# A change to a kernel

A Trainium2 kernel in raw Bass. Each change is traced through the code before it is run; then its result is given, and at the end why.

## The inputs

From the reference program:

~~~python
kernel_name = 'mk_decoder_postln_d1_seqx_r8_d9b96c'
~~~

The reference program's inputs, by name, type and shape:

~~~text
x: float32 [1, 1024, 128]
ctx_1024: float32 [1, 6404, 128]
L0_attn_U: float32 [128, 32]
L0_xattn_Wq: float32 [128, 128]
L0_xattn_bq: float32 [128]
L0_xattn_Wk: float32 [128, 128]
L0_xattn_bk: float32 [128]
L0_xattn_Wv: float32 [128, 128]
L0_xattn_bv: float32 [128]
L0_xattn_Wo: float32 [128, 128]
L0_xattn_bo: float32 [128]
L0_ffn_clip_x: float32 [1]
L0_ffn_clip_down: float32 [1]
L0_ffn_w_gate: float32 [352, 128]
L0_ffn_w_up: float32 [352, 128]
L0_ffn_w_down: float32 [128, 352]
~~~

## The kernel

This version passes the check below. Parts that the changes do not touch are left out, as marked.

~~~python
from contextlib import ExitStack
import concourse.bass as bass
from concourse import mybir
F32 = mybir.dt.float32
BF16 = mybir.dt.bfloat16
I32 = mybir.dt.int32
ALU = mybir.AluOpType
ACT = mybir.ActivationFunctionType
AX = mybir.AxisListType
P = 128
D = 128
R = 32
T = 1024
TQ = T // P
HQ = 512
S = 6404
NT = -(-S // P)
LAST = S - (NT - 1) * P
CT = 3
NC = NT // CT
CK = CT * P
H = 16
DH = D // H
G = 4
NG = H // G
KR = 96
BU = 3
BPC = CT * G // BU
NP = 8
VPC = 4
AHEAD = 5
DVE_ROWS = 5
PHASES = NG * (T // HQ)
LAST_UNITS = (CT - 1) * G + 1
LAST_BPC = LAST_UNITS // BU
BPP = (NC - 1) * BPC + LAST_BPC
BLOCKS = PHASES * BPP
I = 352
IT = -(-I // P)
ISPANS = [(P, 0, 2), (I - 2 * P, 2, 3)]
EPS = 1e-5
QMAX = 127.0
ROUND = 1.5 * 2.0 ** 23
SCORE_LIMIT = 60.0
SCALE = float(DH) ** -0.5
assert NT == NC * CT and 2 * BPC == NP and NC % 4 == 1 and LAST <= P // G
assert LAST_UNITS % BU == 0 and LAST_BPC == 3 and BLOCKS % NP == 0
def decoder_layer(nc, x, ctx_in, U, Wq, bq, Wk, bk, Wv, bv, Wo, bo, clip_x, clip_down,
                  w_gate, w_up, w_down, out, score_limit=SCORE_LIMIT):
    stack = ExitStack()
    with stack:
        def sb(name, shape, dt=F32):
            return stack.enter_context(nc.sbuf_tensor(name, shape, dt))
        def sem(name):
            return stack.enter_context(nc.semaphore(name))
        k_parts_dram = nc.dram_tensor("k_parts_dram", [NC, 3, P, CK], BF16, kind="Internal")
        q_parts_dram = nc.dram_tensor("q_parts_dram", [2, 3, P, HQ], BF16, kind="Internal")
        shift_dram = nc.dram_tensor("shift_dram", [2, NG, 3, G, HQ], BF16, kind="Internal")
        ps = stack.enter_context(nc.psum_tensor("ps", [P, 8, 512], F32))
        ACC = [6, 7]
        ident = sb("ident", [P, P])
        ident_bf = sb("ident_bf", [P, P], BF16)
        zeros_bf = sb("zeros_bf", [P, 512], BF16)
        ones_row = sb("ones_row", [1, P])
        two = sb("two", [P, 1])
        eps_col = sb("eps_col", [P, 1])
        round_col = sb("round_col", [P, 1])
        last_rows = sb("last_rows", [P, G])
        wq_sb = sb("wq_sb", [D, D])
        wk_sb = sb("wk_sb", [D, D])
        wq_turned = sb("wq_turned", [D, D])
        wk_turned = sb("wk_turned", [D, D])
# ... lines 73 to 87 left out
        attn_den = sb("attn_den", [P, TQ])
        attn_rden = sb("attn_rden", [P, TQ])
        o_t = sb("o_t", [P, T])
        stats = sb("stats", [P, TQ, 6])
        mean_var = sb("mean_var", [P, TQ, 2])
        rstd = sb("rstd", [P, TQ])
        shift = sb("shift", [P, TQ])
        res = sb("res", [P, TQ, D])
        x1 = sb("x1", [P, TQ, D])
        x1_bo = sb("x1_bo", [P, TQ, D])
        x2 = sb("x2", [P, TQ, D])
        ctx_nat = sb("ctx_nat", [P, 4, CT, D])
        ctx_t = sb("ctx_t", [P, 2, CK])
        kf = sb("kf", [P, 2, CK])
        bias_rows = sb("bias_rows", [2, D])
        bias_turned = sb("bias_turned", [2, D])
        k_parts = sb("k_parts", [P, 4, 3, CK], BF16)
        q_parts = sb("q_parts", [P, 2, 3, HQ], BF16)
        qf = sb("qf", [P, 2, HQ])
        qr = sb("qr", [P, 2, HQ])
        k_abs = sb("k_abs", [P, NC])
        q_abs = sb("q_abs", [P, 2])
        kq_max = sb("kq_max", [P, 3])
        bound = sb("bound", [1, D])
        flag = sb("flag", [1, 1], I32)
        v_all = sb("v_all", [P, NT, H, DH + 1])
        k_op = sb("k_op", [P, 2, G, CK], BF16)
        q_op = sb("q_op", [P, 2, G, HQ], BF16)
        v_op = sb("v_op", [P, 2, CT, G * (DH + 1)])
        probs = sb("probs", [P, NP, BU, 512])
        acc_sb = sb("acc_sb", [P, HQ])
        att_rden = sb("att_rden", [P, 4, G])
        att = sb("att", [P, 4, PHASES + 1, G, DH])
        row_max = sb("row_max", [P, 4, G])
        chunk_max = sb("chunk_max", [P, 4, G])
        shift_f = sb("shift_f", [16, 2, P])
        shift_parts = sb("shift_parts", [16, 3, P], BF16)
        w_gu = sb("w_gu", [P, 2, IT, D])
        w_dn = sb("w_dn", [P, I])
        w_gu_max = sb("w_gu_max", [P, 2, IT])
        w_gu_scale = sb("w_gu_scale", [P, 2, IT])
        w_gu_inv = sb("w_gu_inv", [P, 2, IT])
        w_dn_s = sb("w_dn_s", [P, 3])
        w_gu_q = sb("w_gu_q", [P, 2, IT, D], BF16)
        w_dn_q = sb("w_dn_q", [P, I], BF16)
        w_gu_t = sb("w_gu_t", [P, 2, I], BF16)
        w_dn_t = sb("w_dn_t", [P, IT, D], BF16)
        dn_diag = sb("dn_diag", [P, D])
        ones_sq = sb("ones_sq", [P, P])
        dn_bc = sb("dn_bc", [P, D])
        gmax = sb("gmax", [P, 8])
        gmax_row = sb("gmax_row", [1, 2])
        act_s = sb("act_s", [P, 8])
        gu_s = sb("gu_s", [P, 2, IT])
        xq_t = sb("xq_t", [P, T], BF16)
        probs_flat = probs.rearrange("p n u t -> p (n u t)")
        attn_e = probs_flat[:, (NP * BU * 512 - TQ * T):].rearrange("p (j t) -> p j t", j=TQ)
        kr = probs[:, 0].rearrange("p u t -> p (u t)").rearrange("p (k t) -> p k t", k=4)
        hq = k_parts.rearrange("p a b c -> p (a b c)")[:, 0:IT * T].rearrange("p (i t) -> p i t", i=IT)
        silu = attn_e[:, 0:IT, :]
        h_f = attn_e[:, IT:2 * IT, :]
        x2_t = attn_e[:, 2 * IT, :]
        x_loaded, u_loaded, w_loaded, ffn_w_loaded = (
            sem("x_loaded"), sem("u_loaded"), sem("w_loaded"), sem("ffn_w_loaded"))
        ctx_loaded = [sem(f"ctx_loaded{i}") for i in range(4)]
        w_turned, wo_loaded, x1_bo_ready = sem("w_turned"), sem("wo_loaded"), sem("x1_bo_ready")
        consts_ready, pe_consts_ready = sem("consts_ready"), sem("pe_consts_ready")
        dve_step, act_step, pool_step = sem("dve_step"), sem("act_step"), sem("pool_step")
        pe_setup, dve_setup, act_setup = sem("pe_setup"), sem("dve_setup"), sem("act_setup")
        dist_done, attn_e_ready, attn_o_done = sem("dist_done"), sem("attn_e_ready"), sem("attn_o_done")
        ctx_turned, ctx_t_ready = sem("ctx_turned"), sem("ctx_t_ready")
        k_projected, v_projected = sem("k_projected"), sem("v_projected")
        kf_ready, k_hi_ready, k_r_ready, k_mid_ready = (
            sem("kf_ready"), sem("k_hi_ready"), sem("k_r_ready"), sem("k_mid_ready"))
        k_parts_ready, v_ready, k_abs_ready = sem("k_parts_ready"), sem("v_ready"), sem("k_abs_ready")
        k_parts_written = [sem(f"k_parts_written{i}") for i in range(4)]
        q_parts_ready, q_parts_written = sem("q_parts_ready"), sem("q_parts_written")
        zero_shift_written, shift_written = sem("zero_shift_written"), sem("shift_written")
        flag_ready = sem("flag_ready")
        k_loaded = [sem("k_loaded0"), sem("k_loaded1")]
        q_loaded = [sem("q_loaded0"), sem("q_loaded1")]
        v_staged = sem("v_staged")
        scores_done, probs_ready, values_done = sem("scores_done"), sem("probs_ready"), sem("values_done")
        acc_copied, acc_turned, acc_free = sem("acc_copied"), sem("acc_turned"), sem("acc_free")
        g_k_loaded, g_q_loaded = sem("g_k_loaded"), sem("g_q_loaded")
        g_scores_done, g_max_taken = sem("g_scores_done"), sem("g_max_taken")
        g_turned, g_shift_step = sem("g_turned"), sem("g_shift_step")
        pe_tail, dve_tail, act_tail = sem("pe_tail"), sem("dve_tail"), sem("act_tail")
        out_written = sem("out_written")
        class Chain:
            def __init__(self, engine, semaphore):
                self.engine, self.semaphore, self.count = engine, semaphore, 0
            def step(self, instruction):
                self.count += 1
                instruction.then_inc(self.semaphore, 1)
                self.engine.wait_ge(self.semaphore, self.count)
        x_rows = x.rearrange("a (p j) d -> (a p) j d", j=TQ)
        out_rows = out.rearrange("a (p j) d -> (a p) j d", j=TQ)
        ctx_flat = ctx_in.rearrange("a s d -> (a s) d")
        ctx_rows = ctx_flat[0:(NT - 1) * P, :].rearrange("(p j) d -> p j d", j=NT - 1)
        def row_bc(ap):
            v = ap.rearrange("(a n) -> a n", a=1)
            return bass.AP(v.tensor, v.offset, [[0, P], [1, ap.shape[0]]])
        block = stack.enter_context(nc.Block())
        def load_k(sp, slot, chunk, group, signal, counter, count):
            src = k_parts_dram[chunk, 0, group, :].rearrange("(d k) t -> d (k t)", k=G)
            offsets = [sp.snap(src.offset + a * (P * CK)) for a in range(3)]
            sp.wait_ge(counter, count)
            for a in range(3):
                sp.dma_start(k_op[32 * a:32 * a + 24, slot, :, :].rearrange("p k t -> p (k t)"),
                             bass.AP(src.tensor, offsets[a], [[0, 3]] + [list(v) for v in src.ap])
                             ).then_inc(signal, 16)
        def load_q(sp, slot, half, group_rows, group, signal, counter=None, count=None):
            src = q_parts_dram[half, 0, group_rows, :].rearrange("(d k) t -> d (k t)", k=G)
            src = bass.AP(src.tensor, sp.snap(src.offset), [[P * HQ, 3]] + [list(v) for v in src.ap])
            if counter is not None:
                sp.wait_ge(counter, count)
            for a in range(3):
                sp.dma_start(q_op[32 * a:32 * a + 24, slot, :, :].rearrange("p k t -> p (k t)"),
                             src).then_inc(signal, 16)
            sp.dma_start(q_op[24:27, slot, :, :].rearrange("p k t -> p (k t)"),
                         shift_dram[half, group].rearrange("j k t -> j (k t)")).then_inc(signal, 16)
        def general_shift_sp(sp):
            with sp.Fori(0, 2) as half:
                with sp.Fori(0, NG) as g:
                    n = half * NG + g
                    load_q(sp, 0, half, bass.ds(g * 32, 32), g, g_q_loaded, g_turned, n + 1)
                    with sp.Fori(0, NC) as c:
                        load_k(sp, 1, c, bass.ds(g * 32, 32), g_k_loaded,
                               g_scores_done, n * (NC * G) + c * G + 1)
                    dst = shift_dram[half, g, 0, :, :]
# ... lines 219 to 223 left out
        def general_shift_dve(dve):
            with dve.Fori(0, 2 * NG) as n:
                dve.memset(row_max[:], -3.0e38).then_inc(g_max_taken, 1)
                with dve.Fori(0, NC) as c:
                    for k in range(G):
                        dve.wait_ge(g_scores_done, n * (NC * G) + c * G + (k + 2))
                        dve.wait_ge(g_max_taken, n * (2 * NC * G + 1) + c * (2 * G) + (2 * k + 1))
                        dve.tensor_reduce(chunk_max[:, :, k], ps[:, 0:4, 0:CK], AX.X, ALU.max
                                          ).then_inc(g_max_taken, 1)
                        dve.wait_ge(g_max_taken, n * (2 * NC * G + 1) + c * (2 * G) + (2 * k + 2))
# ... lines 234 to 249 left out
        def general_shift_pe(pe):
            pe.sem_inc(g_scores_done, 1)
            pe.sem_inc(g_turned, 1)
            with pe.Fori(0, 2 * NG) as n:
                with pe.Fori(0, NC) as c:
                    pe.wait_ge(g_q_loaded, 64 * n + 64)
                    pe.wait_ge(g_k_loaded, n * (48 * NC) + c * 48 + 48)
                    for k in range(G):
                        pe.wait_ge(g_max_taken, n * (2 * NC * G + 1) + c * (2 * G) + (2 * k + 1))
                        for j in range(4):
                            last = pe.matmul(ps[:, j, 0:CK], q_op[0:KR, 0, k, P * j:P * j + P],
                                             k_op[0:KR, 1, k, :], start=True, stop=True)
                        last.then_inc(g_scores_done, 1)
                pe.wait_ge(g_max_taken, n * (2 * NC * G + 1) + (2 * NC * G + 1))
# ... lines 264 to 266 left out
        def _(sp):
            sp.dma_start(x_nat[:], x_rows).then_inc(x_loaded, 16)
            def load_ctx(c0, k):
                sp.dma_start(ctx_nat[:, k % 4], ctx_rows[:, bass.ds((c0 + k) * CT, CT), :]
                             ).then_inc(ctx_loaded[k % 4], 16)
            def store_k(c0, k):
                sp.wait_ge(k_parts_ready, c0 + (k + 1))
                sp.dma_start(k_parts_dram[c0 + k].rearrange("a p t -> p a t"), k_parts[:, k % 4]
                             ).then_inc(k_parts_written[k % 4], 16)
            for k in range(4):
                load_ctx(0, k)
# ... lines 278 to 293 left out
            sp.dma_start(shift_dram[:].rearrange("a g j k t -> (a g) (j k t)"),
                         bass.AP(zeros_bf[0:8, :].tensor, zeros_bf[0:8, :].offset,
                                 [list(zeros_bf[0:8, :].ap[0]), [0, 3 * G], [1, HQ]])
                         ).then_inc(zero_shift_written, 16)
            sp.wait_ge(k_parts_written[0], 16)
            for a in range(3):
                src = k_parts_dram[0, a, 0:32, :].rearrange("(d k) t -> d (k t)", k=G)
                sp.dma_start(k_op[32 * a:32 * a + 24, 0, :, :].rearrange("p k t -> p (k t)"),
                             bass.AP(src.tensor, src.offset, [[0, 3]] + [list(v) for v in src.ap])
                             ).then_inc(k_loaded[0], 16)
            with sp.Fori(2, NC // 4) as r:
                c0 = r * 4
                for k in range(4):
                    sp.wait_ge(ctx_turned, c0 + (k - 3))
                    load_ctx(c0, k)
                    store_k(c0 - 8, k + 2)
            last = NC - 1
            sp.wait_ge(ctx_turned, last - 3)
            sp.dma_start(ctx_nat[:, 0, 0:CT - 1], ctx_rows[:, last * CT:last * CT + CT - 1, :]
                         ).then_inc(ctx_loaded[0], 16)
            tail = ctx_flat[S - P // G:S, :]
            sp.dma_start(ctx_nat[:, 0, CT - 1],
                         bass.AP(tail.tensor, tail.offset, [[0, G]] + [list(v) for v in tail.ap])
                         ).then_inc(ctx_loaded[0], 16)
            store_k(NC - 9, 2)
            for half in range(2):
                sp.wait_ge(q_parts_ready, half + 1)
                sp.dma_start(q_parts_dram[half].rearrange("a p t -> p a t"), q_parts[:, half]
                             ).then_inc(q_parts_written, 16)
            for c in range(NC - 6, NC - 4):
                store_k(c - c % 4, c % 4)
            sp.wait_ge(zero_shift_written, 16)
            sp.wait_ge(q_parts_written, 32)
            load_q(sp, 0, 0, slice(0, 32), 0, q_loaded[0])
            sp.wait_ge(k_parts_written[1], 16)
            load_k(sp, 1, 1, slice(0, 32), k_loaded[1], scores_done, AHEAD)
            for c in range(NC - 4, NC):
                store_k(c - c % 4, c % 4)
            def all_written():
                for slot in range(4):
                    sp.wait_ge(k_parts_written[slot], 16 * len(range(slot, NC, 4)))
            sp.wait_ge(flag_ready, 1)
            with sp.If(sp.value_load(flag[0:1, 0:1]) > 0):
                all_written()
                sp.wait_ge(k_loaded[1], 48)
                general_shift_sp(sp)
                sp.wait_ge(shift_written, 48 * 2 * NG)
                load_q(sp, 0, 0, slice(0, 32), 0, g_q_loaded, g_turned, 2 * NG + 1)
                load_k(sp, 1, 1, slice(0, 32), g_k_loaded, g_scores_done, 2 * NG * NC * G + 1)
            sp.wait_ge(k_parts_written[2], 16)
            with sp.Fori(0, 2) as half:
                for ph in range(NG):
                    f0 = half * (NG * BPP) + ph * BPP
                    even = ph % 2
                    def load(slot, before, chunk, group):
                        load_k(sp, slot, chunk, slice(32 * group, 32 * group + 32), k_loaded[slot],
                               scores_done, before + AHEAD)
                    if ph == 0:
                        with sp.If(f0 > 0):
                            load(1, f0, 1, 0)
                        load(0, f0 + BPC, 2, 0)
                        all_written()
                    with sp.Fori(1 if ph == 0 else 0, NC // 2) as r:
                        load(1 - even, f0 + r * (2 * BPC), r * 2 + 1, ph)
                        load(even, f0 + r * (2 * BPC) + BPC, r * 2 + 2, ph)
                    if ph < NG - 1:
                        load_q(sp, 1 - even, half, slice(32 * ph + 32, 32 * ph + 64), ph + 1,
                               q_loaded[1 - even])
                    else:
                        with sp.If(half < 1):
                            load_q(sp, 1 - even, 1, slice(0, 32), 0, q_loaded[1 - even])
                    load(1 - even, f0 + (NC - 1) * BPC, 0, (ph + 1) % NG)
            sp.wait_ge(k_loaded[0], 48 * (4 * NC + 1))
            sp.wait_ge(dve_tail, TAIL_OUT)
            sp.dma_start(out_rows[:, 0:DVE_ROWS, :], res[:, 0:DVE_ROWS, :]).then_inc(out_written, 16)
            sp.wait_ge(out_written, 32)
        @block.gpsimd
        def _(pool):
            chain = Chain(pool, pool_step)
            chain.step(pool.memset(ident[:], 0.0))
            chain.step(pool.affine_select(out=ident[:], in_=ident[:], compare_op=ALU.not_equal,
                                          fill=1.0, base=0, pattern=[[-1, P]], channel_multiplier=1))
            pool.memset(n_sel[:], 0.0)
            pool.memset(two[:], 2.0)
            pool.memset(y_rhs[:], 0.0)
            chain.step(pool.memset(last_rows[:], 1.0))
            pool.memset(eps_col[:], EPS)
            pool.memset(round_col[:], ROUND)
            chain.step(pool.memset(y_lhs[:], 0.0))
            pool.memset(n_sel[:, R:R + 1], -0.5)
            pool.memset(y_lhs[R:R + 1, :], 1.0).then_inc(pe_consts_ready, 1)
            pool.wait_ge(pe_consts_ready, 1)
            for w, turned in ((wk_sb, wk_turned), (wq_sb, wq_turned), (bias_rows, bias_turned)):
                pool.wait_ge(w_loaded, W_LOADS)
                pool.tensor_copy(turned[:].rearrange("p (g d k) -> p g d k", g=NG, k=G),
                                 w[:].rearrange("p (g k d) -> p g d k", g=NG, k=G)
                                 ).then_inc(w_turned, 1)
            def third_part(c0, k):
                pool.wait_ge(k_mid_ready, c0 + (k + 1))
                pool.tensor_tensor(k_parts[:, k % 4, 2, :], kr[:, k % 4, :], k_parts[:, k % 4, 1, :],
                                   ALU.subtract).then_inc(k_parts_ready, 1)
            for k in range(4):
                third_part(0, k)
            chain.step(pool.affine_select(out=last_rows[:], in_=last_rows[:], compare_op=ALU.is_ge,
                                          fill=0.0, base=LAST - P // G, pattern=[[-(P // G), G]],
                                          channel_multiplier=1))
            chain.step(pool.affine_select(out=last_rows[:], in_=last_rows[:], compare_op=ALU.is_ge,
# ... lines 401 to 403 left out
            pool.memset(v_all[:, :, :, DH:DH + 1], 1.0)
            chain.step(pool.memset(k_op[:], 1.0))
            pool.tensor_copy(ident_bf[:], ident[:])
            pool.memset(q_op[:], 0.0).then_inc(consts_ready, 1)
            pool.memset(ones_row[:], 1.0)
            pool.memset(ones_sq[:], 1.0).then_inc(probs_ready, 2)
            for k in range(4):
                third_part(4, k)
            with pool.Fori(2, NC // 4) as r:
                for k in range(4):
                    third_part(r * 4, k)
# ... lines 415 to 422 left out
        def _(act):
# ... lines 424 to 433 left out
            def turn_ctx(c0, k, first):
                act.wait_ge(ctx_turned, c0 + (k + 1))
                if not (first and k < 2):
                    act.wait_ge(v_projected, c0 + (k - 1))
                act.activation(ctx_t[:, k % 2, :], ps[:, k % 2, 0:CK], ACT.Copy).then_inc(ctx_t_ready, 1)
            def whole(c0, k, first):
                act.wait_ge(k_projected, c0 + (k + 1))
                if not (first and k < 2):
                    act.wait_ge(k_r_ready, c0 + (k - 1))
                act.activation(kf[:, k % 2, :], ps[:, 2 + k % 2, 0:CK], ACT.Identity,
                               bias=bias_cols[:, 0:1]).then_inc(kf_ready, 1)
            def first_part(c0, k, first):
                if not first:
                    act.wait_ge(k_parts_written[k % 4], c0 * 4 + 16 * (k // 4))
                act.wait_ge(kf_ready, c0 + (k + 1))
                act.activation(k_parts[:, k % 4, 0, :], kf[:, k % 2, :], ACT.Copy
                               ).then_inc(k_hi_ready, 1)
            def second_part(c0, k):
                act.wait_ge(k_r_ready, c0 + (k + 1))
                act.activation(k_parts[:, k % 4, 1, :], kr[:, k % 4, :], ACT.Copy
                               ).then_inc(k_mid_ready, 1)
            def prepare(c0, k, first, fresh):
                if not fresh or k >= 1:
                    if first and k == 1:
                        act.wait_ge(dve_setup, V_BIAS)
                    whole(c0, k - 1, first)
                turn_ctx(c0, k, first)
                if not fresh or k >= 1:
                    first_part(c0, k - 1, first)
                if not fresh or k >= 2:
                    second_part(c0, k - 2)
# ... lines 465 to 488 left out
            for half in range(2):
# ... lines 490 to 492 left out
                act.activation(q_parts[:, half, 0, :], qf[:, half, :], ACT.Copy).then_inc(act_setup, 1)
            with act.Fori(2, NC // 4) as r:
                for k in range(4):
                    prepare(r * 4, k, False, False)
# ... lines 497 to 502 left out
            act.wait_ge(k_parts_ready, NC)
            with act.Fori(0, BLOCKS // NP) as r:
                for s in range(NP):
                    act.wait_ge(scores_done, r * NP + (s + 1 + AHEAD))
                    act.activation(probs[:, s], ps[:, 3 * (s % 2):3 * (s % 2) + 3, :], ACT.Exp,
                                   scale=SCALE).then_inc(probs_ready, 1)
# ... lines 509 to 513 left out
            def norm(signal, target):
                act.wait_ge(dve_tail, signal)
                for j in range(DVE_ROWS, TQ):
                    last = act.activation(target[:, j, :], res[:, j, :], ACT.Identity,
                                          scale=rstd[:, j:j + 1], bias=shift[:, j:j + 1])
                return last
# ... lines 520 to 526 left out
            for rows, a, b in ISPANS:
                for i in range(a, b):
                    act.wait_ge(pe_tail, TAIL_GU + 2 * i)
                    act.wait_ge(dve_tail, TAIL_XQ)
                    bank = 4 * (i % 2)
                    act.activation(silu[0:rows, i, :], ps[0:rows, bank:bank + 2, :], ACT.Silu,
                                   scale=gu_s[0:rows, 0, i:i + 1]).then_inc(act_tail, 1)
            act.preload_act_table(ACT.Sqrt)
# ... lines 535 to 543 left out
        def spread(dve, js):
            for j in js:
                last = dve.bn_stats(stats[:, j, :], res[:, j, :])
            return last
        def moments(dve):
            for j in range(TQ):
                last = dve.bn_aggr(mean_var[:, j, :], stats[:, j, :])
            return last
        def normalise(dve, target, js):
            for j in js:
                last = dve.tensor_scalar(target[:, j, :], res[:, j, :], mean_var[:, j, 0:1],
                                         rstd[:, j:j + 1], ALU.subtract, ALU.mult)
            return last
        @block.vector
        def _(dve):
# ... lines 559 to 569 left out
            def split(c0, k, first, between=None):
                kk = k % 2
                dve.wait_ge(v_projected, c0 + (k + 1))
                dve.tensor_tensor(
                    v_all[:, bass.ds((c0 + k) * CT, CT), :, 0:DH],
                    ps[:, 4 + kk, 0:CK].rearrange("p (j h d) -> p j h d", j=CT, d=DH),
                    bass.AP(bv_bc[:].tensor, bv_bc[:].offset,
                            [list(bv_bc[:].ap[0]), [0, CT], [DH, H], [1, DH]]),
                    ALU.add).then_inc(v_ready, 1)
                dve.wait_ge(kf_ready, c0 + (k + 1))
# ... lines 580 to 656 left out
            split(4, 3, False)
            with dve.Fori(2, NC // 4) as r:
                for k in range(4):
                    split(r * 4, k, False)
            def largest():
                dve.wait_ge(k_abs_ready, NC)
                dve.tensor_reduce(kq_max[:, 0:1], k_abs[:], AX.X, ALU.max)
                chain.step(dve.tensor_reduce(kq_max[:, 1:2], q_abs[:], AX.X, ALU.max))
                dve.tensor_tensor(kq_max[:, 2:3], kq_max[:, 0:1], kq_max[:, 1:2], ALU.mult
                                  ).then_inc(dve_setup, 1)
# ... lines 667 to 675 left out
            dve.wait_ge(flag_ready, 1)
            with dve.If(dve.value_load(flag[0:1, 0:1]) > 0):
                general_shift_dve(dve)
            def stage(slot, m, tile, head):
                dve.wait_ge(values_done, m * VPC + 1)
                dve.tensor_copy(
                    v_op[:, slot].rearrange("p j (h d) -> p j h d", h=G),
                    v_all[:, bass.ds(tile, CT), head:head + G, :]).then_inc(v_staged, 1)
            def copy_acc(parity, m):
                dve.wait_ge(values_done, m * VPC + (VPC + 1))
                dve.tensor_copy(acc_sb[:], ps[:, ACC[parity], :]).then_inc(acc_copied, 1)
            def divide_acc(slot, parity, count):
                dve.wait_ge(acc_turned, count)
                turned = ps[:, ACC[parity], :].rearrange("p (j k d) -> p j k d", j=4, k=G)
                dve.reciprocal(att_rden[:], turned[:, :, :, DH]).then_inc(acc_copied, 1)
                dve.wait_ge(acc_copied, 2 * count)
                rden = att_rden[:].rearrange("p j k -> p (j k)")
                dve.tensor_tensor(
                    att[:, :, bass.ds(slot, 1)].rearrange("p j o k d -> p j (o k) d"),
                    turned[:, :, :, 0:DH],
                    bass.AP(rden.tensor, rden.offset, [list(rden.ap[0]), [G, 4], [1, G], [0, DH]]),
                    ALU.mult).then_inc(acc_free, 1)
            dve.tensor_tensor(v_all[:, NT - 1].rearrange("p (g k) d -> p g k d", k=G),
                              v_all[:, NT - 1].rearrange("p (g k) d -> p g k d", k=G),
                              bass.AP(last_rows[:].tensor, last_rows[:].offset,
                                      [list(last_rows[:].ap[0]), [0, NG], [1, G], [0, DH + 1]]),
                              ALU.mult).then_inc(v_ready, 1)
            dve.wait_ge(v_ready, NC + 1)
            with dve.Fori(0, 2) as half:
                for ph in range(NG):
                    m = half * (NG * NC) + ph * NC
                    even, head = ph % 2, ph * G
                    stage(even, m, 0, head)
                    copy_acc(1 - even, m)
                    stage(1 - even, m + 1, CT, head)
                    divide_acc(half * NG + ph, 1 - even, half * NG + (ph + 1))
                    with dve.Fori(1, NC // 2) as r:
                        stage(even, m + r * 2, r * (2 * CT), head)
                        stage(1 - even, m + r * 2 + 1, r * (2 * CT) + CT, head)
                    stage(even, m + (NC - 1), (NC - 1) * CT, head)
            copy_acc(1, PHASES * NC)
            divide_acc(PHASES, 1, PHASES + 1)
            dve.wait_ge(x1_bo_ready, 1)
            for b in range(2):
# ... lines 720 to 738 left out
            def norm(std, target):
                dve.wait_ge(act_tail, std)
                chain.step(dve.reciprocal(rstd[:], rstd[:]))
                dve.scalar_tensor_tensor(out=shift[:], in0=mean_var[:, :, 0], scalar=-1.0, in1=rstd[:],
                                         op0=ALU.mult, op1=ALU.mult).then_inc(dve_tail, 1)
                normalise(dve, target, range(DVE_ROWS)).then_inc(dve_tail, 1)
# ... lines 745 to 747 left out
            def global_scale(column, signal):
                dve.wait_ge(pe_tail, signal)
                dve.tensor_reduce(gmax_row[:, column:column + 1], ps[0:1, 2, 0:P], AX.X, ALU.max
                                  ).then_inc(dve_tail, 1)
                dve.wait_ge(pe_tail, signal + 1)
                chain.step(dve.tensor_scalar(act_s[:, 2 * column:2 * column + 1], ps[:, 2, P:P + 1],
                                             sig[:, column:column + 1], None, ALU.mult))
                dve.reciprocal(act_s[:, 2 * column + 1:2 * column + 2],
                               act_s[:, 2 * column:2 * column + 1]).then_inc(dve_tail, 1)
# ... lines 757 to 770 left out
            for rows, a, b in ISPANS:
                for i in range(a, b):
                    dve.wait_ge(pe_tail, TAIL_GU + 2 * i + 1)
                    dve.wait_ge(act_tail, ACT_SILU + i)
                    bank = 4 * (i % 2) + 2
                    dve.scalar_tensor_tensor(
                        out=h_f[0:rows, i, :], in0=ps[0:rows, bank:bank + 2, :].rearrange("p b t -> p (b t)"),
                        scalar=gu_s[0:rows, 1, i:i + 1], in1=silu[0:rows, i, :],
                        op0=ALU.mult, op1=ALU.mult).then_inc(dve_tail, 1)
# ... lines 780 to 795 left out
            for b in range(2):
                js = slice(4 * b, 4 * b + 4)
                dve.wait_ge(pe_tail, TAIL_DOWN + b)
                chain.step(dve.scalar_tensor_tensor(
# ... lines 800 to 809 left out
        def _(pe):
# ... lines 811 to 823 left out
            def turn(c0, k, first):
                pe.wait_ge(ctx_loaded[k % 4], c0 * 4 + 16)
                if not (first and k < 2):
                    pe.wait_ge(ctx_t_ready, c0 + (k - 1))
                for j in range(CT):
                    last = pe.transpose(ps[:, k % 2, P * j:P * j + P], ctx_nat[:, k % 4, j, :], ident[:])
                last.then_inc(ctx_turned, 1)
            def project(c0, k, first):
                pe.wait_ge(ctx_t_ready, c0 + (k + 1))
                if not (first and k < 2):
                    pe.wait_ge(kf_ready, c0 + (k - 1))
                    pe.wait_ge(v_ready, c0 + (k - 1))
                pe.matmul(ps[:, 2 + k % 2, 0:CK], wk_turned[:], ctx_t[:, k % 2, :],
                          start=True, stop=True).then_inc(k_projected, 1)
                for j in range(CT):
                    last = pe.matmul(ps[:, 4 + k % 2, P * j:P * j + P],
                                     ctx_t[:, k % 2, P * j:P * j + P], wv_sb[:], start=True, stop=True)
                last.then_inc(v_projected, 1)
            def prepare(c0, k):
                turn(c0, k, False)
                project(c0, k - 1, False)
# ... lines 845 to 863 left out
            def attend(j):
                pe.wait_ge(attn_e_ready, j + 1)
                for b in range(2):
                    last = pe.matmul(ps[:, 4 + b, :], x_nat[:, j, :], attn_e[:, j, HQ * b:HQ * b + HQ],
                                     start=(j == 0), stop=(j == TQ - 1), skip_group_check=True)
                if j == TQ - 1:
                    last.then_inc(attn_o_done, 1)
# ... lines 871 to 898 left out
            for half in range(2):
                pe.matmul(ps[:, 6 + half, :], wq_turned[:], x_t[:, HQ * half:HQ * half + HQ],
                          start=True, stop=True).then_inc(pe_setup, 1)
            with pe.Fori(2, NC // 4) as r:
                for k in range(4):
                    prepare(r * 4, k)
            pe.wait_ge(act_setup, ACT_Q + 1)
            pe.wait_ge(consts_ready, 1)
            pe.matmul(ps[:, ACC[0], :], zeros_bf[:, 0:P], zeros_bf[:], start=True, stop=True
                      ).then_inc(values_done, VPC + 1)
            pe.matmul(ps[:, ACC[1], :], ident_bf[:], k_op[:, 1].rearrange("p k t -> p (k t)")[:, 0:HQ],
                      start=True, stop=True).then_inc(scores_done, AHEAD)
            pe.wait_ge(ctx_loaded[0], 16 * (NC // 4) + 32)
            pe.wait_ge(ctx_t_ready, NC - 2)
            for j in range(CT):
                last = pe.transpose(ps[:, 0, P * j:P * j + P], ctx_nat[:, 0, j, :], ident[:])
            last.then_inc(ctx_turned, 1)
            project(NC - 1, -1, False)
            project(NC - 1, 0, False)
            pe.wait_ge(dve_setup, V_KQ)
            pe.transpose(ps[0:1, 1, 0:P], kq_max[:, 2:3], ident[:]).then_inc(pe_setup, 1)
            pe.wait_ge(flag_ready, 1)
            with pe.If(pe.value_load(flag[0:1, 0:1]) > 0):
                general_shift_pe(pe)
                pe.wait_ge(g_q_loaded, 64 * (2 * NG + 1))
                pe.wait_ge(g_k_loaded, 48 * (2 * NG * NC + 1))
            pe.wait_ge(v_ready, NC)
            pe.wait_ge(kf_ready, NC)
            def scores(slot, q, ph, last_chunk, s):
                for u in range(BU):
                    bank = BU * ((ph * BPP + s) % 2) + u
                    j, k = divmod(s * BU + u, G)
                    if last_chunk and j == CT - 1:
                        for k in range(G):
                            a = P // G * k
                            last = pe.matmul(ps[a:a + P // G, bank, :],
                                             k_op[0:KR, slot, k, P * j + a:P * j + a + P // G],
                                             q_op[0:KR, q, k, :], start=True, stop=True,
                                             skip_group_check=True)
                    else:
                        last = pe.matmul(ps[:, bank, :], k_op[0:KR, slot, k, P * j:P * j + P],
                                         q_op[0:KR, q, k, :], start=True, stop=True)
                last.then_inc(scores_done, 1)
            def values(slot, ph, first_block, j, last_chunk, first=False, a=0, b=HQ):
                for k in range(G):
                    block, u = divmod(j * G + (0 if last_chunk and j == CT - 1 else k), BU)
                    last = pe.matmul(ps[32 * k:32 * k + DH + 1, ACC[ph % 2], a:b],
                                     v_op[:, slot, j, (DH + 1) * k:(DH + 1) * (k + 1)],
                                     probs[:, (first_block + block) % NP, u, a:b], start=first,
                                     stop=True, skip_group_check=True)
                last.then_inc(values_done, 2 if last_chunk and j == CT - 1 else 1)
            def chunk(ph, c, i=None, reach=0):
                m = ph * NC + c
                slot, q = m % 2, ph % 2
                f = ph * BPP + c * BPC
                def at(count, step):
                    return count if i is None else i * (reach * step) + count
                for s in range(LAST_BPC if c == NC - 1 else BPC):
                    pe.wait_ge(probs_ready, at(f + s + 1, BPC))
                    scores(slot, q, ph, c == NC - 1, s)
                    if s == 2:
                        pe.wait_ge(k_loaded[1 - slot], at(48 * ((m + 1) // 2 + 1), 24))
                    if s == (2 if c == NC - 1 else 3):
                        pe.wait_ge(v_staged, at(m + 1, 1))
                    if s == 3:
                        if c == 0:
                            pe.wait_ge(acc_free, ph + 1)
                        values(slot, ph, f, 0, False, first=c == 0)
                    elif c == 0 and ph == 0:
                        pass
                    elif c == 0:
                        values(1 - slot, ph - 1, f - LAST_BPC, s, True)
                    elif s == 1:
                        values(1 - slot, ph, f - BPC, 2, False)
                    else:
                        values(1 - slot, ph, f - BPC, 1, False, a=s * (HQ // 4), b=(s + 2) * (HQ // 4))
                    if c == 1 and s == 2:
                        turn_acc(1 - q, ph + 1)
            def turn_acc(parity, count):
                pe.wait_ge(acc_copied, 2 * count - 1)
                for j in range(4):
                    last = pe.transpose(ps[:, ACC[parity], P * j:P * j + P], acc_sb[:, P * j:P * j + P],
                                        ident[:])
                last.then_inc(acc_turned, 1)
            pe.wait_ge(k_loaded[0], 48)
            for ph in range(PHASES):
                pe.wait_ge(q_loaded[ph % 2], 64 * (ph // 2 + 1))
                chunk(ph, 0)
                chunk(ph, 1)
                with pe.Fori(0, (NC - 5) // 2) as i:
                    chunk(ph, 2, i, 2)
                    chunk(ph, 3, i, 2)
                for c in range(NC - 3, NC):
                    chunk(ph, c)
            for j in range(CT):
                pe.wait_ge(probs_ready, BLOCKS + min(j + 1, 2))
                values((PHASES * NC - 1) % 2, PHASES - 1, BLOCKS - LAST_BPC, j, True)
            def turn_att(half):
                for st in range(4):
                    last = pe.transpose(ps[:, half, P * st:P * st + P],
                                        att[:, st, 1 + 4 * half:5 + 4 * half].rearrange(
                                            "p g k d -> p (g k d)"), ident[:])
                last.then_inc(pe_tail, 1)
            def project_out(half):
                pe.wait_ge(act_tail, half + 1)
                for st in range(4):
                    j = 4 * half + st
                    last = pe.matmul(ps[:, WO_BANKS[half], P * st:P * st + P],
                                     o_t[:, P * j:P * j + P], wo_sb[:], start=True, stop=True)
                last.then_inc(pe_tail, 1)
            turn_att(0)
            turn_acc(1, PHASES + 1)
            project_out(0)
            pe.wait_ge(acc_free, PHASES + 2)
            turn_att(1)
            pe.matmul(ps[:, 4, 0:D], ones_sq[:], dn_diag[:], start=True, stop=True).then_inc(pe_tail, 1)
            wt = ps[:, 5, :].bitcast(BF16)
            for rows, a, b in ISPANS:
# ... lines 1017 to 1029 left out
            for j in range(TQ):
                pe.transpose(ps[:, j // 4, P * (j % 4):P * (j % 4) + P], x2[:, j, :], ident[:])
            def spread_max(column, at, first):
                pe.wait_ge(dve_tail, at)
                pe.transpose(ps[0:1, 2, 0:P], gmax[:, column:column + 1], ident[:]).then_inc(pe_tail, 1)
                pe.wait_ge(dve_tail, at + 1)
                pe.matmul(ps[:, 2, P:P + 1], ones_row[:], gmax_row[:, first:first + 1], start=True,
                          stop=True).then_inc(pe_tail, 1)
# ... lines 1038 to 1059 left out
W_LOADS = 16 * 6
FFN_LOADS = 16 * 7
SETUP_XT, SETUP_YT, SETUP_BIAS, SETUP_NROW, SETUP_NCOL, SETUP_OT, SETUP_X1T = 1, 2, 3, 4, 5, 6, 7
SETUP_Q = 8
SETUP_BOUND = 10
V_XT, V_Y, V_BIAS, V_YL, V_NROW, V_NORMS, V_RES, V_VAR, V_X1, V_KQ = 1, 2, 3, 4, 5, 6, 7, 8, 9, 10
ACT_SIG, ACT_OT, ACT_STD1, ACT_X1T, ACT_Q = 2, 3, 4, 5, 6
TAIL_ATT_T, TAIL_WO = (1, 3), (2, 6)
TAIL_DN_BC, TAIL_W_T, TAIL_MAX2, TAIL_GU, TAIL_MAX3, TAIL_DOWN = 4, 5, 7, 9, 15, 17
WO_BANKS = [6, 2]
TAIL_VAR2, TAIL_NORM2, TAIL_X2, TAIL_GM2, TAIL_S2, TAIL_XQ = 4, 7, 8, 9, 11, 12
TAIL_GU_FREE = 12
TAIL_GM3, TAIL_S3, TAIL_HQ, TAIL_VAR3, TAIL_NORM3, TAIL_OUT = 16, 18, 19, 22, 23, 24
ACT_STD2, ACT_X2, ACT_XR, ACT_SILU, ACT_HR, ACT_STD3, ACT_OUT = 3, 4, 5, 6, 9, 11, 12
_INS = ['x', 'ctx_1024', 'L0_attn_U', 'L0_xattn_Wq', 'L0_xattn_bq', 'L0_xattn_Wk', 'L0_xattn_bk',
        'L0_xattn_Wv', 'L0_xattn_bv', 'L0_xattn_Wo', 'L0_xattn_bo', 'L0_ffn_clip_x',
        'L0_ffn_clip_down', 'L0_ffn_w_gate', 'L0_ffn_w_up', 'L0_ffn_w_down']
def kernel(**inputs):
    import numpy as _np
    import concourse.bacc as _bacc
    from concourse import mybir as _mybir
    from concourse.bass_utils import run_bass_kernel_spmd as _run
    nc = _bacc.Bacc("TRN2", target_bir_lowering=False, num_devices=1)
    arrays, args = {}, []
    for name in _INS:
        a = _np.ascontiguousarray(inputs[name])
        arrays[f"in_{name}_dram"] = a
        args.append(nc.dram_tensor(f"in_{name}_dram", a.shape, _mybir.dt.from_np(a.dtype),
                                   kind="ExternalInput").ap())
    args.append(nc.dram_tensor("out_0_dram", (1, T, D), F32, kind="ExternalOutput").ap())
# ... lines 1090 to 1093 left out
~~~

## The check

Each version is built for the chip and then run in the instruction-level simulator with its race detector on. The run must end, and the outputs must be finite and agree with the reference within bounds. A version can fail by a data race, a semaphore race, a deadlock, NaN or inf, wrong values, a read of memory that it has not written, or a refusal by the build. The simulator fills memory that was never written with NaN and refuses most reads of bytes that still belong to an earlier tile.

## Change 1, to the kernel above

~~~diff
--- before.py
+++ after.py
@@ -25,6 +25,7 @@
 NG = H // G
 KR = 96
 BU = 3
+KS = 4
 BPC = CT * G // BU
 NP = 8
 VPC = 4
@@ -43,7 +44,7 @@
 ROUND = 1.5 * 2.0 ** 23
 SCORE_LIMIT = 60.0
 SCALE = float(DH) ** -0.5
-assert NT == NC * CT and 2 * BPC == NP and NC % 4 == 1 and LAST <= P // G
+assert NT == NC * CT and 2 * BPC == NP and NC % KS == 1 and NG % KS == 0 and LAST <= P // G
 assert LAST_UNITS % BU == 0 and LAST_BPC == 3 and BLOCKS % NP == 0
 def decoder_layer(nc, x, ctx_in, U, Wq, bq, Wk, bk, Wv, bv, Wo, bo, clip_x, clip_down,
                   w_gate, w_up, w_down, out, score_limit=SCORE_LIMIT):
@@ -111,7 +112,7 @@
         bound = sb("bound", [1, D])
         flag = sb("flag", [1, 1], I32)
         v_all = sb("v_all", [P, NT, H, DH + 1])
-        k_op = sb("k_op", [P, 2, G, CK], BF16)
+        k_op = sb("k_op", [P, KS, G, CK], BF16)
         q_op = sb("q_op", [P, 2, G, HQ], BF16)
         v_op = sb("v_op", [P, 2, CT, G * (DH + 1)])
         probs = sb("probs", [P, NP, BU, 512])
@@ -164,7 +165,7 @@
         q_parts_ready, q_parts_written = sem("q_parts_ready"), sem("q_parts_written")
         zero_shift_written, shift_written = sem("zero_shift_written"), sem("shift_written")
         flag_ready = sem("flag_ready")
-        k_loaded = [sem("k_loaded0"), sem("k_loaded1")]
+        k_loaded = [sem(f"k_loaded{i}") for i in range(KS)]
         q_loaded = [sem("q_loaded0"), sem("q_loaded1")]
         v_staged = sem("v_staged")
         scores_done, probs_ready, values_done = sem("scores_done"), sem("probs_ready"), sem("values_done")
@@ -325,8 +326,8 @@
             sp.wait_ge(zero_shift_written, 16)
             sp.wait_ge(q_parts_written, 32)
             load_q(sp, 0, 0, slice(0, 32), 0, q_loaded[0])
-            sp.wait_ge(k_parts_written[1], 16)
-            load_k(sp, 1, 1, slice(0, 32), k_loaded[1], scores_done, AHEAD)
+            for c in range(1, KS):
+                load_k(sp, c, c, slice(0, 32), k_loaded[c], k_parts_written[c], 16)
             for c in range(NC - 4, NC):
                 store_k(c - c % 4, c % 4)
             def all_written():
@@ -340,30 +341,29 @@
                 sp.wait_ge(shift_written, 48 * 2 * NG)
                 load_q(sp, 0, 0, slice(0, 32), 0, g_q_loaded, g_turned, 2 * NG + 1)
                 load_k(sp, 1, 1, slice(0, 32), g_k_loaded, g_scores_done, 2 * NG * NC * G + 1)
-            sp.wait_ge(k_parts_written[2], 16)
+            all_written()
             with sp.Fori(0, 2) as half:
                 for ph in range(NG):
                     f0 = half * (NG * BPP) + ph * BPP
-                    even = ph % 2
                     def load(slot, before, chunk, group):
                         load_k(sp, slot, chunk, slice(32 * group, 32 * group + 32), k_loaded[slot],
                                scores_done, before + AHEAD)
-                    if ph == 0:
-                        with sp.If(f0 > 0):
-                            load(1, f0, 1, 0)
-                        load(0, f0 + BPC, 2, 0)
-                        all_written()
-                    with sp.Fori(1 if ph == 0 else 0, NC // 2) as r:
-                        load(1 - even, f0 + r * (2 * BPC), r * 2 + 1, ph)
-                        load(even, f0 + r * (2 * BPC) + BPC, r * 2 + 2, ph)
+                    def next_phase(group):
+                        for k in range(KS):
+                            done = BPP if k == KS - 1 else (NC - KS + k + 1) * BPC
+                            load((ph + 1 + k) % KS, f0 + done, k, group)
+                    with sp.Fori(0, NC // KS - 1) as r:
+                        for k in range(KS):
+                            load((ph + k) % KS, f0 + r * (KS * BPC) + (k + 1) * BPC, r * KS + (k + KS), ph)
+                    load(ph % KS, f0 + (NC - KS) * BPC, NC - 1, ph)
                     if ph < NG - 1:
-                        load_q(sp, 1 - even, half, slice(32 * ph + 32, 32 * ph + 64), ph + 1,
-                               q_loaded[1 - even])
+                        load_q(sp, 1 - ph % 2, half, slice(32 * ph + 32, 32 * ph + 64), ph + 1,
+                               q_loaded[1 - ph % 2])
+                        next_phase(ph + 1)
                     else:
                         with sp.If(half < 1):
-                            load_q(sp, 1 - even, 1, slice(0, 32), 0, q_loaded[1 - even])
-                    load(1 - even, f0 + (NC - 1) * BPC, 0, (ph + 1) % NG)
-            sp.wait_ge(k_loaded[0], 48 * (4 * NC + 1))
+                            load_q(sp, 1 - ph % 2, 1, slice(0, 32), 0, q_loaded[1 - ph % 2])
+                            next_phase(0)
             sp.wait_ge(dve_tail, TAIL_OUT)
             sp.dma_start(out_rows[:, 0:DVE_ROWS, :], res[:, 0:DVE_ROWS, :]).then_inc(out_written, 16)
             sp.wait_ge(out_written, 32)
@@ -924,7 +924,7 @@
                 pe.wait_ge(g_k_loaded, 48 * (2 * NG * NC + 1))
             pe.wait_ge(v_ready, NC)
             pe.wait_ge(kf_ready, NC)
-            def scores(slot, q, ph, last_chunk, s):
+            def scores(kslot, q, ph, last_chunk, s):
                 for u in range(BU):
                     bank = BU * ((ph * BPP + s) % 2) + u
                     j, k = divmod(s * BU + u, G)
@@ -932,11 +932,11 @@
                         for k in range(G):
                             a = P // G * k
                             last = pe.matmul(ps[a:a + P // G, bank, :],
-                                             k_op[0:KR, slot, k, P * j + a:P * j + a + P // G],
+                                             k_op[0:KR, kslot, k, P * j + a:P * j + a + P // G],
                                              q_op[0:KR, q, k, :], start=True, stop=True,
                                              skip_group_check=True)
                     else:
-                        last = pe.matmul(ps[:, bank, :], k_op[0:KR, slot, k, P * j:P * j + P],
+                        last = pe.matmul(ps[:, bank, :], k_op[0:KR, kslot, k, P * j:P * j + P],
                                          q_op[0:KR, q, k, :], start=True, stop=True)
                 last.then_inc(scores_done, 1)
             def values(slot, ph, first_block, j, last_chunk, first=False, a=0, b=HQ):
@@ -955,9 +955,9 @@
                     return count if i is None else i * (reach * step) + count
                 for s in range(LAST_BPC if c == NC - 1 else BPC):
                     pe.wait_ge(probs_ready, at(f + s + 1, BPC))
-                    scores(slot, q, ph, c == NC - 1, s)
-                    if s == 2:
-                        pe.wait_ge(k_loaded[1 - slot], at(48 * ((m + 1) // 2 + 1), 24))
+                    scores(m % KS, q, ph, c == NC - 1, s)
+                    if s == 2 and m + 1 < PHASES * NC:
+                        pe.wait_ge(k_loaded[(m + 1) % KS], at(48 * ((m + 1) // KS + 1), 48 // KS))
                     if s == (2 if c == NC - 1 else 3):
                         pe.wait_ge(v_staged, at(m + 1, 1))
                     if s == 3:
@@ -985,9 +985,9 @@
                 pe.wait_ge(q_loaded[ph % 2], 64 * (ph // 2 + 1))
                 chunk(ph, 0)
                 chunk(ph, 1)
-                with pe.Fori(0, (NC - 5) // 2) as i:
-                    chunk(ph, 2, i, 2)
-                    chunk(ph, 3, i, 2)
+                with pe.Fori(0, (NC - 5) // KS) as i:
+                    for c in range(2, 2 + KS):
+                        chunk(ph, c, i, KS)
                 for c in range(NC - 3, NC):
                     chunk(ph, c)
             for j in range(CT):
~~~

### Trace

1. Hunks, in order.
   - `KS = 4` is added.
   - The assert now asks `NC % KS == 1` and `NG % KS == 0`.
   - `k_op` becomes `[P, KS, G, CK]` BF16.
   - `k_loaded` becomes four semaphores.
   - SP preload: slots 1 to 3 are loaded with `load_k(sp, c, c, ..., k_loaded[c], k_parts_written[c], 16)`. The old slot 1 load had waited on `scores_done, AHEAD`.
   - SP main loop: `all_written()` moves ahead of the loop. Loads go to slots `(ph + k) % KS`, `next_phase` is new, and the final wait on `k_loaded[0]` goes.
   - PE `scores` takes a `kslot`, and `chunk` waits on `k_loaded[(m + 1) % KS]`, guarded at the end.
   - The PE loop runs `(NC - 5) // KS` trips of four chunks.

2. Constants: NT = 51, LAST = 4, NC = 17, CK = 384, BPC = 4, BPP = 67, PHASES = 8, BLOCKS = 536. 17 % 4 = 1 and 4 % 4 = 0, so the asserts hold. `k_op` grows from 6144 to 12288 bytes per partition. The total cannot be formed, since lines 73 to 87 are left out. The growth itself is 6 KiB.

3. Who fills the new slots? `pool.memset(k_op[:], 1.0)` covers all four, and rows 24 to 31 and the like keep the ones as before. Slots 1 to 3 are then written in rows 32a to 32a+23. `consts_ready` follows that memset through `chain.step`. Whether SP waits for it lies in lines 278 to 293, left out; no finding rests there.

4. Slot agreement. PE uses `m % KS` with m = 17*ph + c, which is (ph + c) % 4.
   - SP phase 0: slots 0 to 3 hold chunks 0 to 3; r = 0 loads chunks 4 to 7 into 0 to 3; r = 2 loads 12 to 15; chunk 16 goes to slot 0.
   - `next_phase` puts chunk 0 of phase 1 in slot 1, and m = 17 gives 17 % 4 = 1.
   - Middle, phase 3: chunk 5 has m = 56, slot 0; SP uses (3 + 1) % 4 = 0.
   - At half 1, m = 68, slot 0; `next_phase` at ph = 3 uses (4 + 0) % 4 = 0. The mapping agrees.

5. Are slots freed before reuse in the main loop? Chunk 4 waits for `scores_done` >= 0 + 4 + 5 = 9, that is, five seed counts plus four blocks of chunk 0. Chunk 16 waits for 13*4 + 5 = 57, chunk 12 finished. `next_phase` k = 0 waits for 56 + 5, chunk 13 finished; k = 3 waits for 67 + 5, chunk 16 finished. The `before + AHEAD` argument closes these. `load_q` follows the chunk 16 wait, when the earlier phase's q slot is long out of use.

6. Do the PE counts match? For m = 0 at s = 2 the wait is `k_loaded[1]` >= 48*(1//4 + 1) = 48. For m = 3 it is `k_loaded[0]` >= 96, chunk 4's load. Inside the Fori, c = 2, i = 2 stands for chunk 10: slot 3 wants 48*(11//4 + 1) = 144, and `at` gives 48 + 2*(4*12) = 144. `probs_ready` advances 16 and `v_staged` 4 per trip. Trips 3 times 4 cover chunks 2 to 13, then 14 to 16 are static. The v slot parity and `% NP` are unchanged, because four chunks are 16 blocks. The last chunk, m = 135, skips its wait, and SP issues no such load in half 1. No cycle appears: a load of chunk n + 4 needs only chunk n's scores.

7. General path: `sp.wait_ge(k_loaded[1], 48)` still precedes reuse of slot 1, and the path uses only slot 1 for k. Slots 2 and 3 keep their data. It closes on `load_k(sp, 1, 1, ..., g_k_loaded, ...)`, which restores chunk 1 there. The interior of the general functions is partly left out.

8. What went with the old wait on `scores_done, AHEAD` before the slot 1 load? On PE the increment of AHEAD = 5 comes from `pe.matmul(ps[:, ACC[1], :], ident_bf[:], k_op[:, 1].rearrange("p k t -> p (k t)")[:, 0:HQ], ...).then_inc(scores_done, AHEAD)`. This matmul reads `k_op` slot 1, all 128 partitions, the first 512 of 1536 elements. The old SP wait for 5 therefore held the DMA into slot 1 until that read had completed. The new load waits only for `k_parts_written[1]` >= 16, which is chunk 1's store to DRAM, far earlier.

9. Does another SP wait before the load order it after that matmul? SP's main waits in program order:
   - `ctx_turned` >= up to 12 in the Fori, then `last - 3` = 13;
   - `k_parts_ready` 11 for chunk 10;
   - `q_parts_ready` 2;
   - `k_parts_ready` 12 and 13 for chunks 11 and 12;
   - `zero_shift_written` and `q_parts_written` 32;
   - then `k_parts_written[1]` 16.

   PE issues the seed matmul after its whole Fori, that is, after turning chunk 15 (`ctx_turned` 16) and projecting chunk 14, and after `act_setup` and `consts_ready`.

10. Could chunk 12's third part imply PE progress beyond the seed? `third_part` 12 needs ACT's `second_part` 12, issued in `prepare` for chunk 14, after `turn_ctx` 14, which needs `ctx_turned` 15. That is reached inside PE's Fori. Counts that PE gives after the seed, such as `ctx_turned` 17 and the projections of chunks 15 and 16, are not needed by `k_parts_ready` 13. `store_k` for chunk 15 would need the projection of chunk 15, but it stands after the new loads in SP's order.

11. Could the left-out lines 278 to 293 hold such a wait? They precede SP's Fori that loads ctx chunks 8 to 15. PE cannot reach the seed before those loads, so a wait there on the seed could not be met. No order comes from them.

12. Bytes: the DMA writes `k_op[32 * a:32 * a + 24, 1, :, :]`, all 1536 elements of the slot, on 72 partitions; the PE read covers the same partitions and elements 0 to 511. PE's later wait on `k_loaded[1]` comes after the seed in its own order and does not hold the DMA back. The Trainium skill's overview page says the engines run in parallel and meet only through semaphores, and that unsynchronised access to the same memory is a hazard. So a write and a read of the same SBUF bytes are unordered.

13. Does the value matter? The seed's ACC[1] goes through `copy_acc(1 - even, m)` and `divide_acc` into `att` slot 0, while `turn_att` reads slots 1 to 8. The ones only keep the discarded quotient finite. Output values probably survive, but the unordered pair stands regardless of them.

14. Slots 2 and 3 have no such reader, and slot 0 was already loaded before and is not read by the seed. The mapping, counts and releases close. The fault that remains is the seed matmul's read of `k_op[:, 1]` against the preload DMA of chunk 1; it precedes the main loop and lacks an ordering edge on every schedule. The forecast is that the race detector reports a data race on `k_op`.

Verdict before the run: it fails with a data race (chance of passing: 5 in 100).

### Result

The version failed with a data race.

~~~text
RaceCondition: Single-core race (core 0)
WRITE(k_op) without proper synchronization with prior op READ(k_op) which is PE instruction #181, but this WRITE is only synchronized with PE instructions through #169. The current op is SDMA packets on HWDGE queue of SP (qSPDynamicHW) engines 0,1,2 (#51 on engine 0).
Prior Instruction I-2420 :  PE Matmult out=[dt.float32@ps_set+3584:[[4096, 128], [1, 512]]] in=[dt.bfloat16@k_op_set+1536:[[6144, 128], [1, 512]], dt.bfloat16@ident_bf_set:[[128, 128], [1, 128]]] start_tensor_calc=True stop_tensor_calc=True tile_size=(128, 128) tile_position=(0, 0)  update:S[scores_done]+=5
Current Instruction I-187 :  SP DMACopy wait:S[k_parts_written1]>=16 out=[dt.bfloat16@k_op_set+1536:[[6144, 24], [1, 1], [1, 1536]]] in=[dt.bfloat16@k_parts_dram_set+147456:[[0, 3], [1536, 8], [1, 1536]]] queue=qSPDynamicHW mode=Copy oob_is_err=True cce_op=AluOpType.bypass single_packet=False ant_dge_precooked=False  update:S[k_loaded1]+=16
~~~

## Trying a fix

Steps 8 to 12 found it: PE #181 (I-2420) reads `k_op_set+1536`, slot 1, and adds 5 to `scores_done`; SP's I-187 writes there after only `k_parts_written1` >= 16, synchronized through PE #169. Only slot 1 needs the old `AHEAD` wait back, beside the store wait.

~~~diff
--- before.py
+++ after.py
@@ -327,6 +327,8 @@
             sp.wait_ge(q_parts_written, 32)
             load_q(sp, 0, 0, slice(0, 32), 0, q_loaded[0])
-            for c in range(1, KS):
+            for c in range(2, KS):
                 load_k(sp, c, c, slice(0, 32), k_loaded[c], k_parts_written[c], 16)
+            sp.wait_ge(k_parts_written[1], 16)
+            load_k(sp, 1, 1, slice(0, 32), k_loaded[1], scores_done, AHEAD)
             for c in range(NC - 4, NC):
                 store_k(c - c % 4, c % 4)
~~~

The count of 5 on `scores_done` arrives only when the seed matmul is complete, so slot 1 is written after its read. The kernel before the change made the same wait ahead of the stores of chunks 13 to 16, so no cycle is expected. Slots 2 and 3 have no seed reader. Slot mapping, releases and load counts recount correctly for all 136 chunks; a hidden fault in the new main loop remains the risk. Chance of passing: 88 in 100.

The patched version passed the check.

The run confirms that the restored wait orders the slot 1 load after the seed's read, and that no further fault shows in the check; the patched version was not run on a chip. The patch cures the fault. It gives up the early load of slot 1, and holds the stores of chunks 13 to 16 behind the wait, as before the change. The loads of slots 2 and 3 do not wait for the seed. No other place needs mending in the printed code.

## Why change 1 failed

The deciding rule, from the overview page of the Trainium skill, is that engines are ordered only by semaphores. A wait on a load's source data orders the load after an earlier reader of its destination only where a chain of waits leads back to that reader's completion. Here the chain reaches PE #169 and stops short of the seed, #181. Before the change, the `AHEAD` count on `scores_done` protected slot 1.

On a chip the order is equally missing, but by the printed code the numbers would likely survive. The seed only fills ACC[1] with finite data, its quotient lands in `att` slot 0, and `turn_att` reads slots 1 to 8. The DMA's own data arrives intact, because PE only reads there (not run).

The trace in hindsight. The forecast was right, and by the real cause. Step 8 decided it by asking what the removed wait had protected; steps 9 and 10 showed that no other SP wait covers the seed.

Recounted: `ctx_turned` 13, `k_parts_ready` 13, thresholds 9, 57, 61 and 72, and the `k_loaded` values 48, 96 and 144 all hold.

Step 3 left the `consts_ready` order to lines not printed. For the preloads of slots 1 to 3 the printed code is enough: Pool waits for its memset of `k_op` before `third_part(4, k)`, and SP waits for `k_parts_ready` 13 before these loads. Step 11 argued soundly about left-out lines without guessing them, and the message bears it out. Step 13's view that outputs survive is not run. The pass of the patched version bears out the slot mapping, counts and SBUF growth of steps 2 to 6 for the build and for the path that the simulator ran.

To carry over. When a preload's wait is swapped for one on its source data, list every earlier reader and writer of the destination slot, setup matmuls and memsets included, and find the semaphore or chain of waits that still orders the overwrite after each.
